# A change to a kernel

A Trainium2 kernel in raw Bass. Each change is traced through the code before it is run; then its result is given, and at the end why.

## The inputs

From the reference program:

~~~python
kernel_name = 'mk_seq_postln_d1_jaxref_r8_b89e8e'
~~~

The reference program's inputs, by name, type and shape:

~~~text
L0_attn_x: float32 [2, 1024, 128]
L0_attn_W_Iq: float32 [128, 128]
L0_attn_W_Ik: float32 [128, 128]
L0_attn_W_Iw: float32 [128, 4]
L0_attn_gate_bias: float32 [4]
L0_attn_head_bias: float32 [16]
L0_attn_W_q: float32 [128, 128]
L0_attn_W_k: float32 [128, 128]
L0_attn_W_v: float32 [128, 128]
L0_attn_W_gv: float32 [128, 128]
L0_attn_W_go: float32 [128, 128]
L0_attn_W_o: float32 [128, 128]
L0_attn_variance_ema: float32 []
L0_ffn_router_w: float32 [128, 14]
L0_ffn_w1: float32 [14, 128, 256]
L0_ffn_b1: float32 [14, 256]
L0_ffn_w2: float32 [14, 256, 128]
L0_ffn_b2: float32 [14, 128]
~~~

## The kernel

This version passes the check below. Parts that the changes do not touch are left out, as marked.

~~~python
import math
from contextlib import ExitStack, contextmanager
import numpy as np
import concourse.bass as bass
from concourse import mybir
ALU = mybir.AluOpType
ACT = mybir.ActivationFunctionType
AX = mybir.AxisListType
F32 = mybir.dt.float32
BF16 = mybir.dt.bfloat16
U32 = mybir.dt.uint32
FP8 = mybir.dt.float8e4
B, T, C = 2, 1024, 128
H, HD = 16, 8
IH, DI = 4, 32
HG = H // IH
# ... lines 17 to 19 left out
P = 128
TILES = T // P
N = B * TILES
# ... lines 23 to 33 left out
V_RING, SIDE_RING, TIE_RING, SOFT_RING = 4, 4, 3, 3
# ... lines 35 to 39 left out
def schedule(rounds):
# ... lines 41 to 52 left out
    for slot in range(heads + 4 * HG + H):
        u, r = divmod(slot, HG)
        t, at = divmod(slot, H)
# ... lines 56 to 100 left out
def build(nc, a, out):
    ctx = ExitStack()
    spots_dram = nc.dram_tensor("spots", (BLOCKS * P, ROW), F32).ap()
    with ctx:
        def sb(name, shape, dt=F32):
            return ctx.enter_context(nc.sbuf_tensor(name, shape, dt))
        def pb(name, shape, dt=F32):
            return ctx.enter_context(nc.psum_tensor(name, shape, dt))
        def sem(name):
            return ctx.enter_context(nc.semaphore(name))
        ident = sb("ident", [P, P])
# ... lines 112 to 114 left out
        w_rot = sb("w_rot", [P, 4 * P])
# ... lines 116 to 127 left out
        turned = sb("turned", [P, 2, 2 * P])
# ... lines 129 to 135 left out
        k_rows = sb("k_rows", [P, H, T], BF16)
# ... lines 137 to 139 left out
        left = sb("left", [P, T])
        scored = sb("scored", [P, V_RING, T])
# ... lines 142 to 149 left out
        soft_probs = sb("soft_probs", [P, SOFT_RING, T])
        turned_probs = sb("turned_probs", [P, 2, HG, T])
        indexer_gate = sb("indexer_gate", [P, N, IH])
        head_gate = sb("head_gate", [P, H])
        minus_gate = sb("minus_gate", [P, H])
# ... lines 155 to 178 left out
        x1 = rows[:, :, 0:C]
# ... lines 180 to 185 left out
        GROUP = 4
# ... lines 187 to 199 left out
        def carve(*shape):
            at, size = carved[0], math.prod(shape)
# ... lines 202 to 204 left out
        def carve_soft(*shape):
            at, size = carved_soft[0], math.prod(shape)
            carved_soft[0] += size
            part = soft[:, 1, at:at + size]
# ... lines 209 to 212 left out
        best, first, route_sum, slot = carve_soft(N), carve_soft(N), carve_soft(N), carve_soft(N)
        slot_id = carve_soft(N).bitcast(U32)
        blocks_of, blocks_to, base = carve_soft(E), carve_soft(E), carve_soft(E)
        expert_of, expert_int = carve_soft(BLOCKS), carve_soft(BLOCKS).bitcast(mybir.dt.int32)
        passed = carve_soft(BLOCKS, E)
# ... lines 218 to 244 stand in the diff
        p_turn = pb("p_turn", [P, T])
# ... lines 246 to 252 stand in the diff
        w1_loaded = [sem(f"w1_loaded{r}") for r in range(W_RING)]
        w2_loaded, b2_loaded = sem("w2_loaded"), sem("b2_loaded")
        route_const, spots_cleared = sem("route_const"), sem("spots_cleared")
        fx_made, fx_copied = sem("fx_made"), sem("fx_copied")
        router_made, route_step, route_exp, rank_made = (
            sem("router_made"), sem("route_step"), sem("route_exp"), sem("rank_made"))
        weights_made, slots_made, experts_made = sem("weights_made"), sem("slots_made"), sem("experts_made")
        scattered = sem("scattered")
        spots_loaded = [sem(f"spots_loaded{k}") for k in range(len(LOADS))]
# ... lines 262 to 270 stand in the diff
            tt(t2, xs[1], ys[2], ALU.mult, back=2)
            tt(e_, t1, p_, ALU.subtract, back=2)
            tt(t3, xs[2], ys[1], ALU.mult, back=2)
            tt(e_, e_, t2, ALU.add, back=2)
            tt(t1, xs[2], ys[2], ALU.mult, back=2)
            tt(e_, e_, t3, ALU.add, back=2)
            tt(e_, e_, t1, ALU.add)
        @contextmanager
        def where_needed(eng, general):
            if general:
# ... lines 281 to 284 left out
        def attention(general):
            tag = "_general" if general else ""
            ROUNDS = (K_MAX if general else K_MIN) // 8
            x_loaded = sem("x_loaded" + tag)
            xT_made, xT_copied = sem("xT_made" + tag), sem("xT_copied" + tag)
            rot_made, rot_used, rot_parts = sem("rot_made" + tag), sem("rot_used" + tag), sem("rot_parts" + tag)
            idx_made, idx_copied = sem("idx_made" + tag), sem("idx_copied" + tag)
            gates_made, gates_tanh, gates_ready, values_made = (
                sem("gates_made" + tag), sem("gates_tanh" + tag), sem("gates_ready" + tag), sem("values_made" + tag))
            rope_loaded = [sem(f"rope_loaded{r}" + tag) for r in range(2)]
            stacked = [sem(f"stacked{r}" + tag) for r in range(2)]
            STACK = 16 * 2 * len(PAIRS)
            means_made, spread_made = sem("means_made" + tag), sem("spread_made" + tag)
            clamped, keys_step, keys_scored = sem("clamped" + tag), sem("keys_step" + tag), sem("keys_scored" + tag)
            logits_made, logits_copied, exp_made, keys_made, tanh_made = (
                sem("logits_made" + tag), sem("logits_copied" + tag), sem("exp_made" + tag), sem("keys_made" + tag), sem("tanh_made" + tag))
            top_step, kept = sem("top_step" + tag), sem("kept" + tag)
            edge_step, sides_made = sem("edge_step" + tag), sem("sides_made" + tag)
            ties_marked, counted = sem("ties_marked" + tag), sem("counted" + tag)
# ... lines 304 to 306 left out
            scores_made, softened = sem("scores_made" + tag), sem("softened" + tag)
            probs_made, probs_turned, probs_ready = (
                sem("probs_made" + tag), sem("probs_turned" + tag), sem("probs_ready" + tag))
            values_done = sem("values_done" + tag)
            out_copied, out_upright = sem("out_copied" + tag), sem("out_upright" + tag)
            att_used, att_gated, att_turned, att_copied, mixed = (
                sem("att_used" + tag), sem("att_gated" + tag), sem("att_turned" + tag), sem("att_copied" + tag), sem("mixed" + tag))
            norm_step, norm_stats, norm_root, norm_done = (
                sem("norm_step" + tag), sem("norm_stats" + tag), sem("norm_root" + tag), sem("norm_done" + tag))
            def head_of(n, g, hh):
                return H * n + HG * g + hh
            def wide(m):
                return m // H % TILES >= 4
            def bank_of(m):
                return 0 if wide(m) else 512 * (m % 2)
            def bank_free(m):
                return m if wide(m) or m and wide(m - 1) else m - 1
            steps = schedule(ROUNDS)
            attention_stage = ExitStack()
            block = attention_stage.enter_context(nc.Block())
            WEIGHTS = 16 * 10
            @block.sync
            def _(sp):
                def load_rope(n):
                    i = n % TILES
                    if n >= 2:
                        sp.wait_ge(rot_used, 2 * (n - 1))
                    sp.dma_start(rope[:, n % 2, :, :], a["rope"][:, i, :, :]).then_inc(rope_loaded[n % 2], 16)
                def stack(n):
                    b, i = divmod(n, TILES)
                    sp.wait_ge(rot_parts, 6 * (n + 1))
                    if b:
                        sp.wait_ge(scores_made, H * TILES)
                    if n >= Q_RING:
                        sp.wait_ge(scores_made, H * (n - Q_RING + 1))
                    for row, (qp, kp) in enumerate(PAIRS):
                        rows = slice(HD * row, HD * (row + 1))
                        sp.dma_start(q_stack[rows, n % Q_RING, :, :],
                                     parts[:, n % 2, qp, 0:P]).then_inc(stacked[n % 2], 16)
# ... lines 346 to 355 stand in the diff
                                          (b1[:], "b1"),
                                          (expert_id[:], "expert_id"), (variance_ema[:], "variance_ema"),
                                          (rank[:], "rank")):
                            sp.dma_start(dst, a[name]).then_inc(loaded, 16)
                        sp.wait_ge(route_const, 2)
                        sp.dma_start(spots_dram.rearrange("(b p) c -> p b c", p=P),
                                     blank[:, :].unsqueeze(1).to_broadcast([P, BLOCKS, ROW])).then_inc(spots_cleared, 16)
# ... lines 363 to 370 left out
            def _(pe):
# ... lines 372 to 376 left out
                def project(n):
                    take_misc(xT_copied, n + 1)
                    if n == 0:
                        pe.wait_ge(x_loaded, 16)
                    nc.tensor.transpose(p_misc[:, 0:P], x1[:, n, :], ident[:]).then_inc(xT_made, 1)
                def rotate(n):
                    take_misc(rot_used, 2 * (n + 1))
                    for m in range(4):
                        last = nc.tensor.matmul(p_misc[:, m * P:(m + 1) * P], w_rot[:, m * P:(m + 1) * P],
                                                xT[:, n % 2, :], start=True, stop=True)
                    last.then_inc(rot_made, 1)
                def index(n):
                    take_misc(idx_copied, 2 * (n + 1))
                    for m in range(2):
                        last = nc.tensor.matmul(p_misc[:, m * P:(m + 1) * P], w_idx[:, m * P:(m + 1) * P],
                                                xT[:, n % 2, :], start=True, stop=True)
                    last.then_inc(idx_made, 1)
# ... lines 394 to 411 left out
                def scores(n, g, hh):
# ... lines 413 to 421 left out
                    for c in range(0, length, 512):
                        d = min(512, length - c)
                        at = bank_of(m) + c
# ... lines 425 to 430 left out
                def turn_probs(n, g, hh):
# ... lines 432 to 435 left out
                    for j in range(n % TILES + 1):
                        at = bank_of(m) + j * P
# ... lines 438 to 461 left out
                def upright(n):
                    take_misc(att_used, 2 * (n + 1))
                    pe.wait_ge(out_copied, n + 1)
                    for g in range(IH):
                        last = nc.tensor.transpose(p_misc[:, g * P:(g + 1) * P], out_turned[:, g, :], ident[:, :])
                    last.then_inc(out_upright, 1)
                def turn(n):
                    take_misc(att_copied, n + 1)
                    pe.wait_ge(att_gated, n + 1)
                    nc.tensor.transpose(p_misc[:, 0:P], attg[:, :], ident[:, :]).then_inc(att_turned, 1)
# ... lines 472 to 477 stand in the diff
                       "scores": scores, "turn_probs": turn_probs, "values": weigh_values,
                       "upright": upright, "turn": turn, "mix": mix}
                with where_needed(pe, general):
# ... lines 481 to 486 stand in the diff
                    act.wait_ge(xT_made, n + 1)
                    nc.scalar.copy(xT[:, n % 2, :], p_misc[:, 0:P]).then_inc(xT_copied, 1)
                def index(n):
                    b, i = divmod(n, TILES)
                    act.wait_ge(idx_made, n + 1)
                    nc.scalar.copy(q_idx[:, n % 2, :], p_misc[:, 0:P]).then_inc(idx_copied, 1)
                    nc.scalar.copy(k_idx[:, b, i * P:(i + 1) * P], p_misc[:, P:2 * P]).then_inc(idx_copied, 1)
                def gate_tanh(n):
# ... lines 495 to 497 left out
                    nc.scalar.activation(gates[:, n % 4, :], p_misc[:, P:GW], ACT.Tanh, scale=0.5).then_inc(gates_tanh, 1)
# ... lines 499 to 537 left out
                def tie(n, g, hh):
# ... lines 539 to 543 left out
                    nc.scalar.activation(ties[:, m % TIE_RING, 1:length + 1], side[:, m % SIDE_RING, 0:length],
                                         ACT.Tanh, scale=-32.0, bias=tie_bias[:, 0:1]).then_inc(ties_marked, 1)
                def probabilities(n, g, hh):
# ... lines 547 to 549 left out
                    p_ = soft_probs[:, m % SOFT_RING, 0:length]
                    nc.scalar.activation(p_, p_, ACT.Exp, scale=-1.0,
                                         bias=neg_max[:, m % (2 * HG):m % (2 * HG) + 1]).then_inc(probs_made, 1)
                def copy_probs(n, g, hh):
# ... lines 554 to 559 left out
                    at = bank_of(m)
                    nc.scalar.copy(turned_probs[:, u % 2, hh, 0:length], p_turn[:, at:at + length]).then_inc(probs_ready, 1)
# ... lines 562 to 564 left out
                        act.wait_ge(out_upright, n)
                    nc.scalar.copy(out_turned[:, :, :], p_val[:, :].rearrange("p (g t) -> p g t", g=IH)).then_inc(out_copied, 1)
# ... lines 567 to 572 stand in the diff
                       "gather": upright, "turn_copy": turn}
                with where_needed(act, general):
                    for step, *w in steps:
                        if step in run:
                            run[step](*w)
            @block.gpsimd
            def _(pool):
                def rotate(n):
                    pool.wait_ge(rot_used, 2 * (n + 1))
                    if n >= 2:
                        pool.wait_ge(stacked[n % 2], STACK * (n // 2))
                    base = 6 * n
                    nc.gpsimd.tensor_tensor(rotated[:, :], turned[:, 0, :], turned[:, 1, :], ALU.add).then_inc(rot_parts, 1)
                    pool.wait_ge(rot_parts, base + 1)
                    nc.gpsimd.tensor_copy(parts[:, n % 2, 0, :], rotated[:, :]).then_inc(rot_parts, 1)
                    pool.wait_ge(rot_parts, base + 2)
                    nc.gpsimd.tensor_tensor(rest[:, :], rotated[:, :], parts[:, n % 2, 0, :], ALU.subtract).then_inc(rot_parts, 1)
                    pool.wait_ge(rot_parts, base + 3)
                    nc.gpsimd.tensor_copy(parts[:, n % 2, 1, :], rest[:, :]).then_inc(rot_parts, 1)
                    pool.wait_ge(rot_parts, base + 4)
                    nc.gpsimd.tensor_tensor(rest[:, :], rest[:, :], parts[:, n % 2, 1, :], ALU.subtract).then_inc(rot_parts, 1)
                    pool.wait_ge(rot_parts, base + 5)
                    nc.gpsimd.tensor_copy(parts[:, n % 2, 2, :], rest[:, :]).then_inc(rot_parts, 1)
# ... lines 596 to 628 left out
                def find_spread(n):
                    if general:
                        return
# ... lines 632 to 638 stand in the diff
                        ins.then_inc(limits_step, 1)
                        count[0] += 1
                        pool.wait_ge(limits_step, count[0])
                    if n == 0:
                        count[0] = 0
# ... lines 644 to 646 left out
                        link(nc.gpsimd.tensor_tensor(head_share[:, :], head_gate[:, :], head_gate[:, :], ALU.mult))
# ... lines 648 to 652 left out
                    link(nc.gpsimd.tensor_scalar(s0, s0, float(T - length), 0.0, op0=ALU.mult, op1=ALU.add))
# ... lines 654 to 656 left out
                    link(nc.gpsimd.tensor_tensor(
                        limits[:, H * n:H * (n + 1)].rearrange("p (g h) -> p g h", g=IH),
                        head_share[:, :].rearrange("p (g h) -> p g h", g=IH),
                        s2.unsqueeze(2).to_broadcast([P, IH, HG]), ALU.mult))
                def score_keys(n, g, hh):
# ... lines 662 to 668 stand in the diff
                        pool.wait_ge(sides_made, m - V_RING + 1)
                    by_pieces(scored[:, m % V_RING, 0:length], keys[:, (IH * n + g) % 2, 0:length],
                              indexer_gate[:, n, g:g + 1], head_gate[:, HG * g + hh:HG * g + hh + 1],
                              ALU.mult, ALU.mult).then_inc(keys_scored, 1)
                def normalise(n):
                    pool.wait_ge(att_used, 2 * (n + 1))
                    nc.gpsimd.tensor_tensor(attg[:, :], att[:, :], gates[:, n % 4, P:2 * P], ALU.mult).then_inc(att_gated, 1)
# ... lines 676 to 697 stand in the diff
                    pool.wait_ge(norm_stats, 2)
                    nc.gpsimd.affine_select(out=ident[:, :], in_=ident[:, :], compare_op=ALU.not_equal, fill=1.0,
# ... lines 700 to 706 left out
                    nc.gpsimd.memset(minus_one[:, :], -1.0).then_inc(norm_stats, 1)
                    nc.gpsimd.memset(values[:, :, :, :], 1.0).then_inc(norm_stats, 1)
# ... lines 709 to 715 stand in the diff
                    pool.wait_ge(loaded, WEIGHTS)
                    nc.gpsimd.tensor_scalar(half_bias[:, :], gate_bias[:, :], 0.5, 0.0, op0=ALU.mult, op1=ALU.add).then_inc(const_made, 1)
# ... lines 718 to 720 left out
                    nc.gpsimd.iota(rows[:, :, C + 1:ROW].bitcast(mybir.dt.int32), [[P, N], [1, 1]], base=0,
# ... lines 722 to 726 left out
                run = {"rotate_parts": rotate, "gate_tanh": gate_half, "logits": logits, "soft": mean_of, "widen": exponentials, "values_of": score_keys, "limits": find_spread,
# ... lines 728 to 733 left out
            def _(dve):
                def rotate(n):
                    dve.wait_ge(rot_made, n + 1)
                    dve.wait_ge(rope_loaded[n % 2], 16 * (n // 2 + 1))
                    if n:
                        dve.wait_ge(rot_parts, 6 * (n - 1) + 1)
                    for m in range(2):
                        nc.vector.tensor_tensor(
                            turned[:, m, :].rearrange("p (a t) -> p a t", a=2),
                            p_misc[:, 2 * m * P:2 * (m + 1) * P].rearrange("p (a t) -> p a t", a=2),
                            rope[:, n % 2, m, :].unsqueeze(1).to_broadcast([P, 2, P]),
                            ALU.mult).then_inc(rot_used, 1)
# ... lines 746 to 751 left out
                def peak(n, g, r):
# ... lines 753 to 760 left out
                    nc.vector.max(top[:, 8 * r:8 * r + 8],
                                  left[:, 0:length] if r else keys[:, u % 2, 0:length]).then_inc(top_step, 1)
# ... lines 763 to 769 left out
                def edge(n, g):
                    u = IH * n + g
                    K = 8 * ROUNDS
                    heads = slice(HG * g, HG * (g + 1))
                    ts = top_scored[:, :, 0:K]
# ... lines 775 to 792 left out
                def need(n, g):
                    u = IH * n + g
                    K = 8 * ROUNDS
# ... lines 796 to 805 left out
                    if general:
                        nc.vector.scalar_tensor_tensor(places[:, :], limits[:, H * n + HG * g:H * n + HG * (g + 1)], 1.0,
                                                       places[:, :], ALU.mult, ALU.subtract).then_inc(edge_step, 1)
# ... lines 809 to 828 left out
                def exact_gates():
                    count = [0]
                    def wait_for(back):
                        if count[0] + 1 > back:
                            dve.wait_ge(exact_step, count[0] + 1 - back)
                        count[0] += 1
                    def tt(o, x_, y_, op, back=1):
                        wait_for(back)
                        nc.vector.tensor_tensor(o, x_, y_, op).then_inc(exact_step, 1)
                    def ts(o, x_, s1, s2, op0, op1=None):
                        wait_for(1)
                        if op1 is None:
# ... lines 841 to 850 stand in the diff
                        tt(t2, t1, s_, ALU.subtract)
                        tt(t3, t1, t2, ALU.subtract)
                        tt(t4, p_, t2, ALU.subtract, back=2)
                        tt(t3, s_, t3, ALU.subtract, back=2)
# ... lines 855 to 883 stand in the diff
                    ts(z, z, -87.0, None, ALU.max)
                    ts(n_, z, 1.44269504088896341, 12582912.0, ALU.mult, ALU.add)
                    ts(n_, n_, -12582912.0, None, ALU.add)
                    ts(r_, n_, -0.693359375, None, ALU.mult)
                    tt(r_, z, r_, ALU.add)
                    ts(rr, n_, 2.12194440e-4, None, ALU.mult)
                    tt(r_, r_, rr, ALU.add)
                    ts(y, r_, 1.9875691500e-4, 1.3981999507e-3, ALU.mult, ALU.add)
                    for c in (8.3334519073e-3, 4.1665795894e-2, 1.6666665459e-1):
# ... lines 893 to 900 stand in the diff
                    nc.vector.memset(rr, 5.0000001201e-1).then_inc(exact_step, 1)
                    fused(rr, y, r_, h1, l1, gate_tmp[:, 12, :], gate_tmp[:, 13, :])
# ... lines 903 to 919 stand in the diff
                    dve.wait_ge(scores_made, m + 1)
                    dve.wait_ge(kept, m + 1)
                    if m >= SOFT_RING:
                        dve.wait_ge(probs_turned, m - SOFT_RING + 1)
                    at = bank_of(m)
                    nc.vector.tensor_tensor_reduce(
                        soft_probs[:, m % SOFT_RING, 0:length], p_max[:, at:at + length],
                        side[:, m % SIDE_RING, 0:length], -1.0 / (SMALL * SMALL * math.sqrt(HD)), 3e38, ALU.add, ALU.min,
                        neg_max[:, m % (2 * HG):m % (2 * HG) + 1]).then_inc(softened, 1)
                def normalise(n):
                    dve.wait_ge(out_upright, n + 1)
                    v = p_misc[:, :].rearrange("p (h d) -> p h d", h=H)
                    nc.vector.reciprocal(inv_den[:, :].unsqueeze(2), v[:, :, HD:HD + 1]).then_inc(att_used, 1)
# ... lines 933 to 938 left out
                def mix(n):
                    dve.wait_ge(mixed, n + 1)
                    nc.vector.tensor_tensor(res[:, :], p_misc[:, 0:C], x1[:, n, :], ALU.add).then_inc(norm_step, 1)
# ... lines 942 to 947 left out
                def layernorm(n):
                    dve.wait_ge(norm_root, n + 1)
                    dve.wait_ge(xT_made, n + 1)
                    nc.vector.tensor_scalar(x1[:, n, :], res[:, :], mv[:, 0:1], rstd[:, 0:1],
# ... lines 952 to 959 stand in the diff
                run = {"rotate_turn": rotate, "gate_values": gate_values, "peak": peak, "strike": strike, "edge": edge,
                       "need": need, "count": count_ties, "keep": keep, "soften": soften,
# ... lines 962 to 968 stand in the diff
            stage = ExitStack()
            block = stage.enter_context(nc.Block())
            @block.vector
            def _(dve):
                count = [SHARES + 7 * N]
                def link(ins):
                    ins.then_inc(limits_step, 1)
                    count[0] += 1
                    dve.wait_ge(limits_step, count[0])
# ... lines 978 to 989 left out
            def _(pe):
                pe.wait_ge(limits_step, SHARES + 7 * N + 7)
                nc.tensor.transpose(p_misc[0:1, 0:P], limit_max[:, 0:1], ident[:, :]).then_inc(flag_made, 1)
            stage.close()
        SHARES = 4
# ... lines 995 to 1018 left out
        def _(pe):
# ... lines 1020 to 1077 left out
            run = {"turn_spots": turn_spots, "hidden": hidden_units, "expert_out": expert_out}
# ... lines 1079 to 1081 left out
        def _(act):
# ... lines 1083 to 1087 left out
            def turn_spots(g):
# ... lines 1089 to 1091 left out
                size = len(blocks_in(g)) * P
                nc.scalar.copy(spots_T[:, g % 2, 0:size], p_xT[g % 2][:, 0:size]).then_inc(spots_copied, 1)
# ... lines 1094 to 1103 left out
            run = {"turn_spots": turn_spots, "hidden": hidden_units}
# ... lines 1105 to 1108 left out
        def _(pool):
# ... lines 1110 to 1132 left out
            for r in range(2):
                pool.wait_ge(out_done[r], 16 * sum(len(blocks_in(g)) for g in range(r, GROUPS, 2)))
        @ffn_block.sync
        def _(sp):
            def load_hidden_weights(b):
                expert = sp.value_load(expert_int[0:1, b:b + 1], min_val=0, max_val=E - 1)
                if b >= W_RING:
                    sp.wait_ge(hid_made, b - W_RING + 1)
                sp.dma_start(w1[:, b % W_RING, :], a["w1"][:, bass.ds(expert * F, F)]).then_inc(w1_loaded[b % W_RING], 16)
            sp.dma_start(w2, a["w2"]).then_inc(w2_loaded, 16)
            sp.dma_start(b2, a["b2"]).then_inc(b2_loaded, 16)
            sp.wait_ge(experts_made, 1)
            for b in range(W_RING):
                load_hidden_weights(b)
            sp.wait_ge(scattered, 16 * N)
# ... lines 1148 to 1154 left out
        def _(dve):
            count = [0]
# ... lines 1157 to 1159 left out
            def step_done():
                dve.wait_ge(route_step, count[0])
# ... lines 1162 to 1182 left out
            nc.vector.reciprocal(rows[:, :, C:C + 1], route_sum[:, :].unsqueeze(2)).then_inc(weights_made, 1)
# ... lines 1184 to 1209 left out
            nc.vector.tensor_copy(slot_id, slot).then_inc(slots_made, 1)
# ... lines 1211 to 1218 left out
            def sums(g):
# ... lines 1220 to 1237 left out
                at = slice(GROUP * (g % 2), GROUP * (g % 2) + k)
                nc.vector.tensor_scalar(veps4[:, at].unsqueeze(2), mv4[:, at, 1:2], EPS, None,
                                        op0=ALU.add).then_inc(end_step, 2)
            def finish(g):
                dve.wait_ge(end_root, g + 1)
                if g >= 2:
                    dve.wait_ge(out_done[g % 2], 16 * sum(len(blocks_in(k)) for k in range(g % 2, g - 1, 2)))
                for b in blocks_in(g):
                    i = b % GROUP
                    at = GROUP * (g % 2) + i
# ... lines 1248 to 1257 left out
def rope_tables():
# ... lines 1259 to 1266 left out
    scale = f32(1.0) + f32(31.0) * ramp
# ... lines 1268 to 1274 left out
def kernel(**inputs):
# ... lines 1276 to 1282 left out
    arrays = {
        "x": v["L0_attn_x"].reshape(B * T, C),
        "w_rot": np.concatenate([wq[:, straight], wk[:, straight], wq[:, swapped], wk[:, swapped]], axis=1),
        "w_idx": np.concatenate([v["L0_attn_W_Iq"], v["L0_attn_W_Ik"]], axis=1),
        "w_gate": np.concatenate([v["L0_attn_W_v"], v["L0_attn_W_gv"], v["L0_attn_W_go"], v["L0_attn_W_Iw"]], axis=1),
        "rope": rope,
        "gate_bias": np.broadcast_to(v["L0_attn_gate_bias"], (P, IH)),
        "variance_ema": np.broadcast_to(v["L0_attn_variance_ema"].reshape(1, 1), (P, 1)),
        "rank": np.broadcast_to(np.arange(K_MAX, dtype=np.float32), (P, K_MAX)),
        "w_o": v["L0_attn_W_o"],
        "router": v["L0_ffn_router_w"],
        "w1": v["L0_ffn_w1"].transpose(1, 0, 2).reshape(P, E * F),
# ... lines 1295 to 1301 stand in the diff
    nc = _bacc.Bacc("TRN2", target_bir_lowering=False, num_devices=1)
    a, feed = {}, {}
    for name, array in arrays.items():
        array = np.ascontiguousarray(array)
        feed[f"in_{name}"] = array
        a[name] = nc.dram_tensor(f"in_{name}", array.shape, mybir.dt.from_np(array.dtype), kind="ExternalInput").ap()
    out = nc.dram_tensor("out", (B * T, C), F32, kind="ExternalOutput").ap()
    build(nc, a, out)
    r = _run(nc, [feed], core_ids=[0])
    return r.results[0]["out"].reshape(B, T, C)
~~~

## The check

Each version is built for the chip and then run in the instruction-level simulator with its race detector on. The run must end, and the outputs must be finite and agree with the reference within bounds. A version can fail by a data race, a semaphore race, a deadlock, NaN or inf, wrong values, a read of memory that it has not written, or a refusal by the build. The simulator fills memory that was never written with NaN and refuses most reads of bytes that still belong to an earlier tile. The race detector takes semaphore waits and drains, with what follows from them, as order. Queue order serves between TensorE's matmuls and transposes, except in the row-tile case below; on another engine it does not order a compute instruction's write after an earlier compute instruction's read, whatever the distance. It also counts as data races, when nothing orders them, two engines on one PSUM bank and 32-partition quadrant, reads included; two matmuls from different row tiles of one tiling mode into one bank and quadrant; and two Pool instructions in which different Q7 cores both read or both write the same 16 partitions, the cores being counted from each operand's start partition. A wait on an engine's compute instruction covers its earlier compute instructions. Most reads of SBUF or PSUM bytes last written under another tensor's name are refused, padding included.

## Change 1, to the kernel above

~~~diff
--- before.py
+++ after.py
@@ -218,27 +218,33 @@
         ones_row = carve_soft(P)[0:1, :]
         stats4, mv4, veps4, rstd4 = (carve_soft(2 * GROUP, 6), carve_soft(2 * GROUP, 2), carve_soft(2 * GROUP),
                                      carve_soft(2 * GROUP))
-        SPLITS, PRODUCT, SUM = 8, 9, 8
-        POOL_PRODUCTS = [j for j in range(1, C // 4) if j % 8 not in (0, 3, 6)]
-        def sums_done(j):
-            return SPLITS + 1 + SUM * j + PRODUCT * sum(k not in POOL_PRODUCTS for k in range(1, j + 1))
-        EXACT_STEPS = sums_done(C // 4 - 1) + 1 + 2 + 8 + 1 + 6 + 1 + 25 + 1 + 25 + 5 + 2
-        x_high = scored[:, 0:2, :].rearrange("p a (n c) -> p (a n) c", c=C)
-        early = turned_probs[:, :, :, :].rearrange("p b h t -> p (b h t)")
-        taken = [0]
-        def early_part(size):
-            at, taken[0] = taken[0], taken[0] + size
-            return early[:, at:at + size]
-        PRODUCT_RING = 4
-        x_low, x_tmp = (early_part(N * C).rearrange("p (n c) -> p n c", c=C) for _ in range(2))
-        wi_all = early_part(4 * IH * C).rearrange("p (m h c) -> p m h c", m=4, h=IH)
-        wi, wi_high, wi_low, wi_tmp = (wi_all[:, m, :, :] for m in range(4))
-        z_tmp = early_part(7 * N * IH * 4).rearrange("p (m n h l) -> p m n h l", m=7, n=N, h=IH)
-        z_products = soft_probs[:, 0:2, :].rearrange("p a t -> p (a t)").rearrange(
-            "p (m n h l) -> p m n h l", m=2 * PRODUCT_RING, n=N, h=IH)
-        z_parts = soft_probs[:, 2, 0:3 * N * IH * 4].rearrange("p (m n h l) -> p m n h l", m=3, n=N, h=IH)
-        gate_tmp = x_tmp.rearrange("p n c -> p (n c)")[:, 0:15 * (N * IH + H)].rearrange("p (m n) -> p m n", m=15)
-        power = turned[:, 0, 0:N * IH + H].bitcast(mybir.dt.int32)
+        LANES, TERMS, CHUNK = 4, C // 4, 2
+        CHUNKS, COLS = TERMS // CHUNK, 2 * P
+        CHUNK_RING, TERM_RING = 8, 4
+        HIGH_BITS = -(1 << 12)
+        PIECES = [range(0, 1), range(1, 2), range(2, 4), range(4, 8), range(8, CHUNKS)]
+        x_lane = turned_probs[:, :, :, :].rearrange("p b h t -> p (b h t)").rearrange("p (k c) -> p k c", k=CHUNKS)
+        halves = k_rows[:, :, :].rearrange("p h t -> p (h t)").bitcast(F32).rearrange(
+            "p (a r c) -> p a r c", a=2, r=CHUNK_RING)
+        x_high, x_low = halves[:, 0, :, :], halves[:, 1, :, :]
+        terms = scored[:, :, :].rearrange("p v t -> p (v t)")[:, 0:4 * TERM_RING * COLS].rearrange(
+            "p (r m c) -> p r m c", r=TERM_RING, m=4)
+        sums = soft_probs[:, :, :].rearrange("p a t -> p (a t)").rearrange("p (m c) -> p m c", c=COLS)
+        whole, error, chain = sums[:, 0:TERM_RING, :], sums[:, TERM_RING:2 * TERM_RING, :], sums[:, 2 * TERM_RING:, :]
+        error_tmp = left[:, 0:COLS]
+        lanes = left[:, COLS:2 * COLS]
+        lane_pairs = left[:, 2 * COLS:3 * COLS].rearrange("p (m n h) -> p m n h", m=4, n=N)
+        w_lane = sb("w_lane", [P, 3, TERMS])
+        gate_tmp = scored[:, :, :].rearrange("p v t -> p (v t)")[:, 0:16 * (N * IH + H)].rearrange(
+            "p (m n) -> p m n", m=16)
+        def term_of(x_, j):
+            k = j // CHUNK
+            at = j % CHUNK * COLS
+            return (x_[:, k, :] if x_ is x_lane else x_[:, k % CHUNK_RING, :])[:, at:at + COLS]
+        def piece_of(k):
+            return next(i for i, ks in enumerate(PIECES) if k in ks)
+        def chained(j):
+            return 2 + 8 * j
         head_bias = sb("head_bias", [P, H])
         p_log = pb("p_log", [P, T])
         p_max = pb("p_max", [P, T])
@@ -246,7 +252,11 @@
         p_val = pb("p_val", [P, 512])
         p_misc = pb("p_misc", [P, 512])
         loaded, const_made, exact_step = sem("weights_loaded"), sem("const_made"), sem("exact_step")
-        product_step, gate_inputs = sem("product_step"), sem("gate_inputs")
+        gate_inputs, exact_made = sem("gate_inputs"), sem("exact_made")
+        lane_loaded = [sem(f"lane_loaded{k}") for k in range(len(PIECES))]
+        high_made, low_made = sem("high_made"), sem("low_made")
+        terms_made, error_step, errors_made = sem("terms_made"), sem("error_step"), sem("errors_made")
+        sums_done, sums_turned = sem("sums_done"), sem("sums_turned")
         val_cleared = sem("val_cleared")
         limits_step, flag_made = sem("limits_step"), sem("flag_made")
         out_done = [sem(f"out_done{r}") for r in range(2)]
@@ -262,9 +272,6 @@
         spots_made, spots_copied = sem("spots_made"), sem("spots_copied")
         hid_made, hid_ready, out_made, out_used = sem("hid_made"), sem("hid_ready"), sem("out_made"), sem("out_used")
         end_step, end_root, end_made = sem("end_step"), sem("end_root"), sem("end_made")
-        def lane_factors(j):
-            return ([v[:, :, 4 * j:4 * j + 4].unsqueeze(2).to_broadcast([P, N, IH, 4]) for v in (x1, x_high, x_low)],
-                    [v[:, :, 4 * j:4 * j + 4].unsqueeze(1).to_broadcast([P, N, IH, 4]) for v in (wi, wi_high, wi_low)])
         def exact_product(tt, p_, e_, t1, t2, t3, xs, ys):
             tt(t1, xs[1], ys[1], ALU.mult)
             tt(p_, xs[0], ys[0], ALU.mult, back=2)
@@ -346,10 +353,14 @@
                         sp.dma_start(k_rows[rows, :, i * P:(i + 1) * P],
                                      parts[:, n % 2, kp, P:2 * P]).then_inc(stacked[n % 2], 16)
                 with where_needed(sp, general):
+                    if not general:
+                        sp.dma_start(w_lane[:, 0, :], a["w_lane"]).then_inc(gate_inputs, 16)
+                        for piece, ks in enumerate(PIECES):
+                            sp.dma_start(x_lane[:, ks.start:ks.stop, :],
+                                         a["x_lane"][:, ks.start:ks.stop, :]).then_inc(lane_loaded[piece], 16)
+                        sp.dma_start(head_bias[:], a["head_bias"]).then_inc(gate_inputs, 16)
                     sp.dma_start(x1, a["x"].rearrange("(n p) c -> p n c", p=P)).then_inc(x_loaded, 16)
                     if not general:
-                        for dst, name in ((wi, "wi"), (head_bias[:], "head_bias")):
-                            sp.dma_start(dst, a[name]).then_inc(gate_inputs, 16)
                         for dst, name in ((w_rot[:], "w_rot"),
                                           (w_idx[:], "w_idx"), (w_gate[:], "w_gate"),
                                           (gate_bias[:], "gate_bias"), (w_o[:], "w_o"), (router[:], "router"),
@@ -472,6 +483,11 @@
                 def mix(n):
                     take_misc(norm_step, 4 * n + 1)
                     nc.tensor.matmul(p_misc[:, 0:C], attT[:, :], w_o[:, :], start=True, stop=True).then_inc(mixed, 1)
+                def turn_sums():
+                    pe.wait_ge(sums_done, 1)
+                    for half_ in range(2):
+                        nc.tensor.transpose(p_turn[:, half_ * P:(half_ + 1) * P], chain[:, 3, half_ * P:(half_ + 1) * P],
+                                            ident[:, :]).then_inc(sums_turned, 1)
                 pe.wait_ge(const_made, 1)
                 pe.wait_ge(loaded, WEIGHTS)
                 run = {"project": project, "rotate": rotate, "index": index, "gates": gate_products, "logits": logits,
@@ -481,6 +497,8 @@
                     for step, *w in steps:
                         if step in run:
                             run[step](*w)
+                        if (step, *w) == ("rotate", 0) and not general:
+                            turn_sums()
             @block.scalar
             def _(act):
                 def project(n):
@@ -567,6 +585,32 @@
                 def turn(n):
                     act.wait_ge(att_turned, n + 1)
                     nc.scalar.copy(attT[:, :], p_misc[:, 0:P]).then_inc(att_copied, 1)
+                def exact_terms():
+                    act.wait_ge(gate_inputs, 16)
+                    act.wait_ge(exact_step, 2)
+                    w_all, w_high, w_low = (w_lane[:, m, :] for m in range(3))
+                    for j in range(TERMS):
+                        w = slice(j, j + 1)
+                        k = j // CHUNK
+                        if j % CHUNK == 0:
+                            act.wait_ge(lane_loaded[piece_of(k)], 16)
+                        if j > TERM_RING:
+                            act.wait_ge(exact_step, chained(j - TERM_RING))
+                            act.wait_ge(errors_made, j - TERM_RING)
+                        made = nc.scalar.activation(whole[:, j % TERM_RING, :] if j else p_turn[:, 0:COLS],
+                                                    term_of(x_lane, j), ACT.Copy, scale=w_all[:, w])
+                        if j:
+                            act.wait_ge(high_made, k + 1)
+                            for m, w_ in enumerate((w_high, w_low)):
+                                nc.scalar.activation(terms[:, j % TERM_RING, m, :], term_of(x_high, j), ACT.Copy,
+                                                     scale=w_[:, w])
+                            act.wait_ge(low_made, k + 1)
+                            for m, w_ in enumerate((w_high, w_low)):
+                                made = nc.scalar.activation(terms[:, j % TERM_RING, 2 + m, :], term_of(x_low, j), ACT.Copy,
+                                                            scale=w_[:, w])
+                        made.then_inc(terms_made, 1)
+                if not general:
+                    exact_terms()
                 act.wait_ge(const_made, 3)
                 run = {"project_copy": project, "index_copy": index, "gate_tanh": gate_tanh, "logits": logits, "soft": soft_gate,
                        "exp": exponentials, "spread": spread_of, "side": side_of_edge, "tie": tie, "prob": probabilities, "copy_probs": copy_probs,
@@ -632,7 +676,7 @@
                     length = (n % TILES + 1) * P
                     u = slice(IH * n, IH * (n + 1))
                     if n == 0:
-                        pool.wait_ge(exact_step, EXACT_STEPS)
+                        pool.wait_ge(exact_made, 1)
                     pool.wait_ge(spread_made, IH * (n + 1))
                     count = [SHARES + 7 * n]
                     def link(ins):
@@ -662,7 +706,7 @@
                     length = (n % TILES + 1) * P
                     m = H * n + HG * g + hh
                     if m == 0:
-                        pool.wait_ge(exact_step, EXACT_STEPS)
+                        pool.wait_ge(exact_made, 1)
                     if hh == 0:
                         pool.wait_ge(keys_made, IH * n + g + 1)
                     if m >= V_RING:
@@ -676,22 +720,31 @@
                 def layernorm(n):
                     pool.wait_ge(norm_step, 4 * n + 4)
                     nc.gpsimd.tensor_tensor(rstd[:, :], veps[:, :], half[:, 0:1], ALU.pow).then_inc(norm_root, 1)
-                def exact_products():
-                    count = [0]
-                    def tt(o, x_, y_, op, back=1):
-                        if count[0] + 1 > back:
-                            pool.wait_ge(product_step, count[0] + 1 - back)
-                        made = nc.gpsimd.tensor_tensor(o, x_, y_, op)
-                        count[0] += 1
-                        made.then_inc(product_step, 1)
-                    pool.wait_ge(exact_step, SPLITS)
-                    for number, j in enumerate(POOL_PRODUCTS):
-                        slot = number % PRODUCT_RING
-                        if number >= PRODUCT_RING:
-                            pool.wait_ge(exact_step, sums_done(POOL_PRODUCTS[number - PRODUCT_RING]))
-                        xs, ws = lane_factors(j)
-                        exact_product(tt, z_products[:, 2 * slot], z_products[:, 2 * slot + 1],
-                                      *(z_parts[:, m] for m in range(3)), xs, ws)
+                def lower_half(k):
+                    r = k % CHUNK_RING
+                    pool.wait_ge(high_made, k + 1)
+                    if k >= CHUNK_RING:
+                        pool.wait_ge(terms_made, CHUNK * (k - CHUNK_RING + 1))
+                    nc.gpsimd.tensor_tensor(x_low[:, r, :], x_lane[:, k, :], x_high[:, r, :],
+                                            ALU.subtract).then_inc(low_made, 1)
+                def exact_errors():
+                    for k in range(3):
+                        lower_half(k)
+                    for j in range(1, TERMS):
+                        r = j % TERM_RING
+                        pool.wait_ge(terms_made, j + 1)
+                        if j > TERM_RING:
+                            pool.wait_ge(exact_step, chained(j - TERM_RING))
+                        first = 3 * (j - 1)
+                        nc.gpsimd.tensor_tensor(error_tmp, terms[:, r, 0, :], whole[:, r, :], ALU.subtract).then_inc(error_step, 1)
+                        pool.wait_ge(error_step, first + 1)
+                        nc.gpsimd.tensor_tensor(error_tmp, error_tmp, terms[:, r, 1, :], ALU.add).then_inc(error_step, 1)
+                        pool.wait_ge(error_step, first + 2)
+                        nc.gpsimd.tensor_tensor(error_tmp, error_tmp, terms[:, r, 2, :], ALU.add).then_inc(error_step, 1)
+                        pool.wait_ge(error_step, first + 3)
+                        nc.gpsimd.tensor_tensor(error[:, r, :], error_tmp, terms[:, r, 3, :], ALU.add).then_inc(errors_made, 1)
+                        if j % 2 and 3 <= (j + 5) // 2 < CHUNKS:
+                            lower_half((j + 5) // 2)
                 if not general:
                     nc.gpsimd.memset(ident[:, :], 0.0).then_inc(norm_stats, 1)
                     nc.gpsimd.memset(future[:, :], 0.0).then_inc(norm_stats, 1)
@@ -709,7 +762,7 @@
                     pool.wait_ge(norm_stats, 9)
                     nc.gpsimd.memset(blank[:, 0:C + 1], 0.0).then_inc(route_const, 1)
                     nc.gpsimd.memset(blank[:, C + 1:ROW], NOWHERE).then_inc(route_const, 1)
-                    exact_products()
+                    exact_errors()
                     nc.gpsimd.tensor_copy(ident_b[:, :], ident[:, :]).then_inc(const_made, 1)
                     nc.gpsimd.tensor_scalar(future_low[:, :], future[:, :], 2.0 ** 40 / -FUTURE, 0.0, op0=ALU.mult, op1=ALU.add).then_inc(norm_stats, 1)
                     pool.wait_ge(norm_stats, 10)
@@ -841,10 +894,8 @@
                             nc.vector.tensor_scalar(o, x_, s1, None, op0=op0).then_inc(exact_step, 1)
                         else:
                             nc.vector.tensor_scalar(o, x_, s1, s2, op0=op0, op1=op1).then_inc(exact_step, 1)
-                    def split(high, low, x_, tmp):
-                        ts(tmp, x_, 4097.0, None, ALU.mult)
-                        tt(low, tmp, x_, ALU.subtract)
-                        tt(high, tmp, low, ALU.subtract)
+                    def split(high, low, x_):
+                        ts(high.bitcast(mybir.dt.int32), x_.bitcast(mybir.dt.int32), HIGH_BITS, None, ALU.bitwise_and)
                         tt(low, x_, high, ALU.subtract)
                     def add_once_rounded(s_, p_, e_, t1, t2, t3, t4):
                         tt(t1, s_, p_, ALU.add)
@@ -855,29 +906,58 @@
                         tt(t3, t3, t4, ALU.add)
                         tt(t3, t3, e_, ALU.add)
                         tt(s_, t1, t3, ALU.add)
-                    xa, xh, xl = x1, x_high[:, :, :], x_low[:, :, :]
-                    split(xh, xl, xa, x_tmp[:, :, :])
-                    split(wi_high[:, :, :], wi_low[:, :, :], wi[:, :, :], wi_tmp[:, :, :])
-                    lanes = [z_tmp[:, m, :, :, :] for m in range(7)]
-                    s_, p_, e_, t1, t2, t3, t4 = lanes
-                    for j in range(C // 4):
-                        if j == 0:
-                            xs, ws = lane_factors(0)
-                            tt(s_, xs[0], ws[0], ALU.mult)
-                        elif j not in POOL_PRODUCTS:
-                            exact_product(tt, p_, e_, t1, t2, t3, *lane_factors(j))
-                            add_once_rounded(s_, p_, e_, t1, t2, t3, t4)
+                    def upper_half(k):
+                        dve.wait_ge(lane_loaded[piece_of(k)], 16)
+                        if k >= CHUNK_RING:
+                            dve.wait_ge(terms_made, CHUNK * (k - CHUNK_RING + 1))
+                            dve.wait_ge(low_made, k - CHUNK_RING + 1)
+                        nc.vector.tensor_scalar(x_high[:, k % CHUNK_RING, :].bitcast(mybir.dt.int32),
+                                                x_lane[:, k, :].bitcast(mybir.dt.int32), HIGH_BITS, None,
+                                                op0=ALU.bitwise_and).then_inc(high_made, 1)
+                    dve.wait_ge(gate_inputs, 16)
+                    split(w_lane[:, 1, :], w_lane[:, 2, :], w_lane[:, 0, :])
+                    for k in range(5):
+                        upper_half(k)
+                    in_psum = [p_turn[:, m * COLS:(m + 1) * COLS] for m in range(3)]
+                    s_, t2, v = in_psum
+                    t1, t3, t4, final = (chain[:, m, :] for m in range(4))
+                    dve.wait_ge(terms_made, 1)
+                    for j in range(1, TERMS):
+                        p_, e_ = whole[:, j % TERM_RING, :], error[:, j % TERM_RING, :]
+                        dve.wait_ge(terms_made, j + 1)
+                        tt(t1, s_, p_, ALU.add)
+                        tt(t2, t1, s_, ALU.subtract)
+                        tt(t3, t1, t2, ALU.subtract)
+                        tt(t4, p_, t2, ALU.subtract, back=2)
+                        tt(v, s_, t3, ALU.subtract, back=2)
+                        tt(v, v, t4, ALU.add)
+                        dve.wait_ge(errors_made, j)
+                        tt(v, v, e_, ALU.add)
+                        if j < TERMS - 1:
+                            tt(s_, t1, v, ALU.add)
                         else:
-                            number = POOL_PRODUCTS.index(j)
-                            slot = number % PRODUCT_RING
-                            dve.wait_ge(product_step, PRODUCT * (number + 1))
-                            add_once_rounded(s_, z_products[:, 2 * slot], z_products[:, 2 * slot + 1], t1, t2, t3, t4)
-                    tt(p_[:, :, :, 0:2], s_[:, :, :, 0:4:2], s_[:, :, :, 1:4:2], ALU.add)
+                            wait_for(1)
+                            nc.vector.tensor_tensor(final, t1, v, ALU.add).then_inc(sums_done, 1)
+                            count[0] -= 1
+                        if j % 2 == 0 and 5 <= (j + 8) // 2 < CHUNKS:
+                            upper_half((j + 8) // 2)
+                    dve.wait_ge(loaded, WEIGHTS)
+                    rotate(0)
+                    for half_ in range(2):
+                        dve.wait_ge(sums_turned, half_ + 1)
+                        wait_for(1)
+                        nc.vector.tensor_copy(
+                            lanes.rearrange("p (b a m) -> p b a m", b=N // 2, a=2)[:, :, half_, :],
+                            p_turn[:, half_ * P:(half_ + 1) * P].rearrange("p (b m) -> p b m", b=N // 2)).then_inc(exact_step, 1)
+                    by_lane = lanes.rearrange("p (n l) -> p n l", l=LANES)
+                    pairs = lane_pairs.rearrange("p m n h -> p (m n h)")[:, 0:2 * N * IH].rearrange("p (n l) -> p n l", l=2)
+                    tt(pairs, by_lane[:, :, 0:4:2], by_lane[:, :, 1:4:2], ALU.add)
                     g_ = [gate_tmp[:, m, :] for m in range(12)]
                     z, n_, r_, rr, y, p_, e_, t1, t2, t3, h1, l1 = g_
                     t4 = gate_tmp[:, 14, :]
-                    tt(z[:, 0:N * IH].rearrange("p (n h) -> p n h", n=N).unsqueeze(3), lanes[1][:, :, :, 0:1],
-                       lanes[1][:, :, :, 1:2], ALU.add)
+                    power = gate_tmp[:, 15, :].bitcast(mybir.dt.int32)
+                    tt(z[:, 0:N * IH].unsqueeze(2), pairs[:, :, 0:1], pairs[:, :, 1:2], ALU.add)
+                    dve.wait_ge(gate_inputs, 32)
                     wait_for(1)
                     nc.vector.tensor_copy(z[:, N * IH:], head_bias[:, :]).then_inc(exact_step, 1)
                     ts(z, z, -1.0, 87.0, ALU.mult, ALU.min)
@@ -893,8 +973,8 @@
                         tt(y, y, r_, ALU.mult)
                         ts(y, y, c, None, ALU.add)
                     def fused(s_, x_, y_, hx, lx, hy, ly):
-                        split(hx, lx, x_, t1)
-                        split(hy, ly, y_, t1)
+                        split(hx, lx, x_)
+                        split(hy, ly, y_)
                         exact_product(tt, p_, e_, t1, t2, t3, (x_, hx, lx), (y_, hy, ly))
                         add_once_rounded(s_, p_, e_, t1, t2, t3, t4)
                     wait_for(1)
@@ -903,17 +983,17 @@
                     tt(y, r_, r_, ALU.mult)
                     fused(r_, rr, y, h1, l1, gate_tmp[:, 12, :], gate_tmp[:, 13, :])
                     ts(r_, r_, 1.0, None, ALU.add)
-                    ts(power[:, :], n_, float(1 << 23), float(127 << 23), ALU.mult, ALU.add)
-                    tt(r_, r_, power[:, :].bitcast(F32), ALU.mult)
+                    ts(power, n_, float(1 << 23), float(127 << 23), ALU.mult, ALU.add)
+                    tt(r_, r_, power.bitcast(F32), ALU.mult)
                     ts(r_, r_, 1.0, None, ALU.add)
                     wait_for(1)
                     nc.vector.reciprocal(indexer_gate[:, :, :],
                                          r_[:, 0:N * IH].rearrange("p (n h) -> p n h", n=N)).then_inc(exact_step, 1)
                     wait_for(1)
                     nc.vector.reciprocal(head_gate[:, :], r_[:, N * IH:]).then_inc(exact_step, 1)
-                    ts(minus_gate[:, :], head_gate[:, :], -1.0, None, ALU.mult)
-                    dve.wait_ge(exact_step, EXACT_STEPS)
-                    assert count[0] == EXACT_STEPS, count[0]
+                    wait_for(1)
+                    nc.vector.tensor_scalar(minus_gate[:, :], head_gate[:, :], -1.0, None, op0=ALU.mult).then_inc(exact_made, 1)
+                    dve.wait_ge(exact_made, 1)
                 def soften(n, g, hh):
                     length = (n % TILES + 1) * P
                     m = head_of(n, g, hh)
@@ -952,8 +1032,6 @@
                                             op0=ALU.subtract, op1=ALU.mult).then_inc(norm_done, 1)
                 if not general:
                     nc.vector.memset(p_val[:, :], 0.0).then_inc(val_cleared, 1)
-                    dve.wait_ge(x_loaded, 16)
-                    dve.wait_ge(gate_inputs, 32)
                     exact_gates()
                 dve.wait_ge(loaded, WEIGHTS)
                 dve.wait_ge(const_made, 3)
@@ -962,7 +1040,7 @@
                        "normalise": normalise, "residual": mix, "layernorm": layernorm}
                 with where_needed(dve, general):
                     for step, *w in steps:
-                        if step in run:
+                        if step in run and (general or (step, *w) != ("rotate_turn", 0)):
                             run[step](*w)
             attention_stage.close()
         def find_limits():
@@ -1295,7 +1373,10 @@
         "w2": v["L0_ffn_w2"].reshape(2 * E, P, P).transpose(1, 0, 2),
         "b1": v["L0_ffn_b1"].reshape(2 * E, P).T,
         "b2": v["L0_ffn_b2"].reshape(1, E * P),
-        "wi": np.broadcast_to(v["L0_attn_W_Iw"].T, (P, IH, C)),
+        "x_lane": np.broadcast_to(v["L0_attn_x"].reshape(8, 256, 32, 4).transpose(0, 3, 2, 1)[:, None],
+                                  (8, IH, 4, 32, 256)).reshape(P, 16, 512),
+        "w_lane": np.broadcast_to(v["L0_attn_W_Iw"].reshape(32, 4, IH).transpose(2, 1, 0)[None],
+                                  (8, IH, 4, 32)).reshape(P, 32),
         "head_bias": np.broadcast_to(v["L0_attn_head_bias"], (P, H)),
         "expert_id": np.broadcast_to(np.arange(E, dtype=np.float32), (P, E)),
     }
~~~

### Trace

1. The hunks in order.
 - Setup: drops the old split buffers. Adds x_lane over turned_probs, x_high/x_low over k_rows, terms and gate_tmp over scored, whole/error/chain over soft_probs, error_tmp/lanes/lane_pairs over left, and a new SBUF tensor w_lane [P,3,32].
 - Semaphores: product_step goes; exact_made, lane_loaded[5], high_made, low_made, terms_made, error_step, errors_made, sums_done and sums_turned come.
 - lane_factors goes.
 - SP: loads w_lane, five x_lane pieces and head_bias before x.
 - PE: turn_sums, two transposes into p_turn[:,0:256], called after ("rotate",0).
 - ACT: exact_terms, 32 terms, the first into p_turn[:,0:256].
 - Pool: waits change to exact_made; exact_errors replaces exact_products.
 - DVE: split by bitwise_and, upper_half, a chain of sums with s_, t2, v in p_turn, rotate(0) pulled in, lane copies from p_turn, power moved into gate_tmp.
 - DVE run loop skips ("rotate_turn",0); host arrays x_lane and w_lane.

2. Sizes. TERMS=32, CHUNK=2, CHUNKS=16, COLS=256. x_lane is 16*512=8192 words, the size of turned_probs (2*4*1024). k_rows is 16*1024 bf16 = 8192 fp32 = 2*8*512. terms is 4*4*256=4096 = scored. sums is 3072/256=12 rows: whole 0-3, error 4-7, chain 8-11. left uses 768 of 1024 words. gate_tmp uses 16*(64+16)=1280 words. All fit. w_lane adds 384 bytes, small growth.

3. Numbers of the split. Mask -4096 clears 12 low bits, leaving 12 significant bits in the high part and at most 12 in the low part, so each cross product fits 24 bits. The Trainium skill says (DVE scalar operands, raw-bit mode) that AND is exact on the 32-bit lane and that an immediate is a raw pattern. The values close.

4. Operands in PSUM. Does a DVE sum read two PSUM inputs? t1=s_+p_: one PSUM. t2=t1-s_: one. t3=t1-t2: one. t4=p_-t2: one. v=s_-t3: one. v=v+t4, v+e_, s_=t1+v: one each, since t1, t3, t4 lie in chain and p_, e_ in soft_probs. Pool operands are all SBUF.

5. Counts on exact_step. The split gives 2. Each j below 31 gives t1,t2,t3,t4,v,v,v,s_ = 8. `chained(j)` = 2+8j: j=1 ends at 10, and ACT at j=5 waits `exact_step` 10 and `errors_made` 1 before rewriting slot 1. At j=4 slot 0 is fresh, because term 0 went to p_turn. At j=31 the last sum goes to sums_done and `count[0] -= 1` restores the count. These agree.

6. Does the chunk ring deadlock? DVE makes k=0..4, then j=2 gives 5, j=8 gives 8 (waits terms_made 2, low_made 1), j=22 gives 15. Pool makes low 0..2, then j=1 gives 3, j=11 gives 8, j=25 gives 15. ACT at j=10 needs high_made 6, issued by DVE at j=2; low_made 6 is issued by Pool at j=5. At j=31 it needs 16 of each, issued at DVE j=22 and Pool j=25. No cycle.

7. Start order across engines. PE waits `const_made` 1, given by Pool after exact_errors; those need only ACT, DVE and SP. SP's wait on `route_const` 2 is met before exact_errors. DVE's rotate(0) needs PE's rotate(0), which needs the ACT copy after exact_terms. PE reaches turn_sums after its own rotate(0) and waits sums_done, already due from DVE. No hang from the printed lines.

8. error_tmp on Pool. At j=1 the last step reads it: `tensor_tensor(error[:, r, :], error_tmp, terms[:, r, 3, :], ALU.add).then_inc(errors_made, 1)`. At j=2 the first step writes `error_tmp` after only `pool.wait_ge(terms_made, 3)`. Does that wait imply errors_made 1? ACT waits errors_made only for j>4, so not at j=2. In the middle, Pool at j=10 waits terms_made 11 and exact_step 50; ACT's term 10 waited errors_made 6 and DVE's chain 6 needed errors_made 6, while the reader is error 9. lower_half, when it falls between, waits only high_made and older terms_made. No wait covers the previous read, and under the check, queue order on Pool does not order a write after an earlier read. A write-after-read race on left[:,0:256], on every schedule.

9. p_turn at the turn. PE: `nc.tensor.transpose(p_turn[:, half_ * P:(half_ + 1) * P], chain[:, 3, ...], ident).then_inc(sums_turned, 1)` for halves 0 and 1. DVE: `dve.wait_ge(sums_turned, half_ + 1)` and then a copy from p_turn[:,0:128]. For half 0 the wait is for 1, so the second transpose may still be writing columns 128-255. Is that another bank? A bank holds 512 fp32; the five PSUM tensors fill 2+2+2+1+1=8 banks, so p_turn starts on a bank and columns 0-255 share bank 0. Both accesses cover all four quadrants. The Trainium skill (PSUM) says different columns of one bank and quadrant still collide. `wait_for(1)` concerns DVE's own exact_step and does not order PE. A second race.

10. Other p_turn accesses: ACT's term 0 is ordered by `dve.wait_ge(terms_made, 1)`. PE's writes follow sums_done, which covers the earlier DVE sums. ACT's later activations write only soft_probs and scored. Clean.

11. gate_tmp over scored, written after the chain: final terms are read by Pool up to error 31, and DVE waited `errors_made` 31 before the last sum. Closed. The lanes in left lie beside error_tmp, columns 256-767, disjoint. Pool's uses of the gates wait `exact_made` 1. The ordering closes.

12. Weighing: values, counts and progress hold by the printed lines. Two unordered pairs remain. The error_tmp write at j=2 against the read at j=1 comes first, early in the run; the bank 0 pair of PE's second transpose and DVE's first copy comes later and is independent. Both are data races, so the forecast is a refusal by the race detector.

Verdict before the run: it fails with a data race (chance of passing: 4 in 100).

### Result

The version failed with a semaphore race.

~~~text
SemaphoreRace: SP (I-58) increments semaphore 103:gate_inputs from 16 to 32 and is not ordered after DVE (I-11123)'s wait for it >= 16, which can be met by SP (I-52) (incremented it to 16) and also by this update: on hardware the wait may pass after either.
~~~

## Trying a fix

The message says that SP I-58's update of `gate_inputs` from 16 to 32 is not ordered after DVE I-11123's wait for 16. The change puts two DMAs on that semaphore, `w_lane` (I-52) and `head_bias` (I-58), with no wait between. DMAs may overlap, so 16 can mix parts of both and `split` can read an unfinished `w_lane`; ACT's wait for 16 has the same slip. The `head_bias` line sets it off. A repair can order its increment after I-52's. An SP wait for 16 there serves all three waits and needs no new semaphore. The races in steps 8 and 9 remain behind this message: the former needs a wait on the previous `errors_made`, the latter a wait for both transposes. Both are mended too.

~~~diff
--- before.py
+++ after.py
@@ -359,4 +359,5 @@
                             sp.dma_start(x_lane[:, ks.start:ks.stop, :],
                                          a["x_lane"][:, ks.start:ks.stop, :]).then_inc(lane_loaded[piece], 16)
+                        sp.wait_ge(gate_inputs, 16)
                         sp.dma_start(head_bias[:], a["head_bias"]).then_inc(gate_inputs, 16)
                     sp.dma_start(x1, a["x"].rearrange("(n p) c -> p n c", p=P)).then_inc(x_loaded, 16)
@@ -736,4 +737,6 @@
                         if j > TERM_RING:
                             pool.wait_ge(exact_step, chained(j - TERM_RING))
+                        if j > 1:
+                            pool.wait_ge(errors_made, j - 1)
                         first = 3 * (j - 1)
                         nc.gpsimd.tensor_tensor(error_tmp, terms[:, r, 0, :], whole[:, r, :], ALU.subtract).then_inc(error_step, 1)
@@ -945,5 +948,5 @@
                     rotate(0)
                     for half_ in range(2):
-                        dve.wait_ge(sums_turned, half_ + 1)
+                        dve.wait_ge(sums_turned, 2)
                         wait_for(1)
                         nc.vector.tensor_copy(
~~~

The second `gate_inputs` increment now follows the first, so a wait for 16 means `w_lane` alone. Pool rewrites `error_tmp` only after its last read, and DVE reads `p_turn` only after both transposes. No count changes: SP waits on its own earlier DMA, Pool on its own earlier instruction, and PE issues both transposes without needing DVE between them, so no cycle arises. The remaining risk is a hidden fault in left-out lines or in the numbers of the new split. Chance of passing: 77 in 100.

The patched version passed the check.

The run confirms that the patched version passes; it was not run on a chip. The `gate_inputs` hunk cures the reported fault. The two other hunks were not run alone, so neither is proven needed. "DVE reads `p_turn` only after both transposes" holds for the two copies: the chain reads it earlier, as in `tt(t2, t1, s_, ALU.subtract)`. SP now issues `head_bias`, `x` and the weights after `w_lane` has landed.

## Why change 1 failed

A `wait_ge` for part of a semaphore's total is sound when it counts whole increments and every later increment is ordered after the wait, or after the increments that it counted. In the kernel before the change, DVE waited only for 32, the total of the `wi` and `head_bias` loads, so no printed wait stood for part of it; the two new waits for 16 do.

A chip would be exposed too: the Trainium skill's DMA page says that the engines of one DMA finish independently, and that two DMAs in flight on one semaphore can fill the count before the first has landed. No run measured how often.

The trace in hindsight. No step examined `gate_inputs`. Step 1 lists "loads w_lane, five x_lane pieces and head_bias before x" but omits that the first and last share a semaphore. Steps 5 and 6 recount other semaphores, and step 12 then says "values, counts and progress hold", without testing what a count of 16 stands for.

Steps 8 and 9 stand as reasoning under the check's rules, though the message names neither pair and no run isolates them; the patched version has neither fault. Step 12 is false where it says "Two unordered pairs remain": the increment for `head_bias` against the two waits for 16 is a further fault. Its forecast of a data race therefore named the wrong kind of failure.

To carry over. When a change adds a wait for part of a semaphore's total, or an increment that an existing wait does not count, list every increment of that semaphore and check that each later one is ordered after the partial wait or after the increments that it counts.
